# A change to a kernel

A Trainium2 kernel in raw Bass. Each change is traced through the code before it is run; then its result is given, and at the end why.

## The kernel

This version passes the check below. Parts that the changes do not touch are left out, as marked.

~~~python
from contextlib import ExitStack
import numpy as np
import concourse.bass as bass
from concourse import mybir
F32 = mybir.dt.float32
F16 = mybir.dt.float16
I32 = mybir.dt.int32
ALU = mybir.AluOpType
ACT = mybir.ActivationFunctionType
AX = mybir.AxisListType
N = 3125
P = 125
T = N // P
D = 256
KD = D // 128
G = 5
GT = T // G
GN = GT * P
SPLIT = ((0, 3 * P), (3 * P, GN))
LN_EPS = 1e-5
DMA_ROWS = ((0, 112), (112, P))
# ... lines 22 to 58 left out
        self.nc, self.ctx, self.sems = nc, ctx, []
    def sem(self, name):
        self.sems.append(self.nc.alloc_semaphore(name))
        return self.sems[-1]
# ... lines 63 to 66 left out
def sb(nc, ctx, name, shape, dt=F32):
    return ctx.enter_context(nc.sbuf_tensor(name, shape, dt))
# ... lines 69 to 80 left out
    return dict(gpsimd=gpsimd)
class Norm:
    def __init__(self, nc, c, ctx, tag, x, h, gamma=None, beta=None):
# ... lines 84 to 87 left out
        self.seen, self.step, self.root, self.even, self.odd, self.gin, self.affine = (
            c.sem(f"{v}{tag}") for v in ("ln_seen", "ln_step", "ln_root", "ln_even", "ln_odd", "ln_gb", "ln_aff"))
    def phase(self):
        return dict(sync=self.sync, vector=self.vector, scalar=self.scalar)
# ... lines 92 to 98 left out
    def sync(self, sp):
        if self.gamma is not None:
            sp.dma_start(self.gb[:, 0, :], rows(self.gamma, P)).then_inc(self.gin, 16)
            sp.dma_start(self.gb[:, 1, :], rows(self.beta, P)).then_inc(self.gin, 16)
# ... lines 103 to 141 left out
        for s, (lo, hi) in enumerate(SPLIT):
# ... lines 143 to 146 left out
W = 2
SB = 8
# ... lines 149 to 161 left out
        self.size = tuple(min(SB, self.chunks - f) for f in self.first)
        self.batches = tuple((b, min(b + BCOLS, self.cols)) for b in range(0, self.cols, BCOLS))
        self.blocks = tuple((b, min(b + 128, self.cols)) for b in range(0, self.cols, 128))
GRAPH = Edges("_e", 53125, W, 2)
ROUTES = 32768
ROUTER = Edges("_f", -(-ROUTES // P) * P + N, W, 2)
NCH, SLOTS, FIRST, SIZE = GRAPH.chunks, GRAPH.slots, GRAPH.first, GRAPH.size
# ... lines 169 to 174 left out
    def sync(self, sp, raw, done):
        for i, cols in enumerate(self.views):
            for q, (lo, hi) in enumerate(GRAPH.blocks):
                sp.dma_start(raw[0:hi - lo, q, i, :], cols[lo:hi]).then_inc(done, 16)
# ... lines 179 to 188 left out
    def sync(self, sp, raw, done):
        sp.wait_ge(self.looped, 1)
        cut = self.full * P
        q, p = self.full // 128, self.full % 128
        for i in range(2):
            cols = self.index[i][0:cut].rearrange("(c l) -> c l", l=P)
            for b, (lo, hi) in enumerate(self.blocks):
                sp.dma_start(raw[0:hi - lo, b, i, :], cols[lo:hi]).then_inc(done, 16)
            sp.dma_start(raw[p:p + 1, q, i, 0:ROUTES - cut], self.index[i][cut:ROUTES].rearrange("(o l) -> o l", o=1)).then_inc(done, 16)
            sp.dma_start(raw[p + 1:p + 1 + T, q, i, :], self.loops[:, :]).then_inc(done, 16)
# ... lines 199 to 208 left out
    ECOLS, W, NCH, SLOTS, HALF, PARTS, BATCHES, RBLOCKS, e = (
        g.cols, g.w, g.chunks, g.slots, g.half, g.parts, g.batches, g.blocks, g.tag)
# ... lines 211 to 251 left out
    chain = sb(nc, ctx, f"chain{e}", [1, 2, NCH])
# ... lines 253 to 256 left out
    rowd = nc.dram_tensor(f"edge_rows{e}", [3, ECOLS * P], F16, kind="Internal").ap()
    lastd = nc.dram_tensor(f"chunk_last{e}", [NCH, 1], F32, kind="Internal").ap()
# ... lines 259 to 282 left out
        for b, (lo, hi) in enumerate(BATCHES):
# ... lines 284 to 350 left out
        for b, (lo, hi) in enumerate(BATCHES):
# ... lines 352 to 467 left out
        for lo in range(0, NCH, 61):
# ... lines 469 to 493 left out
        for b, (lo, hi) in enumerate(BATCHES):
# ... lines 495 to 497 left out
        for k, (b, lo, hi) in enumerate(subs):
# ... lines 499 to 512 left out
        for b, (lo, hi) in enumerate(BATCHES):
# ... lines 514 to 576 left out
    return dict(sync=sync, gpsimd=gpsimd, tensor=tensor, scalar=scalar, vector=vector)
ROW = 2 * D
ZC = D + 8
CELL = ROW + 8
RING = 16
ERING = 20
LAG = 12
def table_phase(nc, c, ctx, tag, h, w_src, w_val, w_dst, biases, scale, table, ktab, ident, bank, ready, park=None):
    w = sb(nc, ctx, f"w{tag}", [128, KD, ROW])
    wk = sb(nc, ctx, f"wk{tag}", [128, KD, D])
    bias = sb(nc, ctx, f"bias{tag}", [P, 3, D])
    ht = sb(nc, ctx, f"ht{tag}", [128, 2, KD, P])
    out = sb(nc, ctx, f"out{tag}", [P, 4, ROW])
    win, turned, ht_ok, sv_mm, k_mm, sv_ok, k_ok, prep, parked = (
        c.sem(f"{x}{tag}") for x in ("t_w", "t_turn", "t_ht", "t_sv", "t_k", "t_svo", "t_ko", "t_prep", "t_park"))
    kept = [c.sem(f"t_kept{b}{tag}") for b in range(4)]
    nw = 3 + (3 if biases else 0)
    def sync(sp):
        for i, wt in enumerate((w_src, w_val)):
            sp.dma_start(w[:, :, i * D:(i + 1) * D], wt.rearrange("(k p) n -> p k n", p=128)).then_inc(win, 16)
        sp.dma_start(wk[:, :, :], w_dst.rearrange("(k p) n -> p k n", p=128)).then_inc(win, 16)
        if biases:
            for i in range(3):
                sp.dma_start(bias[:, i, :], rows(biases[i], P)).then_inc(win, 16)
        for t in range(T):
            sp.wait_ge(sv_ok, t + 1)
            for r0, r1 in DMA_ROWS:
                sp.dma_start(table[t * P + r0:t * P + r1, :], out[r0:r1, t % 4, :]).then_inc(kept[t % 4], 16)
        if park is not None:
            for r0, r1 in DMA_ROWS:
                sp.dma_start(park[r0:r1], h[r0:r1, :, :].rearrange("p t d -> p (t d)")).then_inc(parked, 16)
            sp.wait_ge(parked, 32)
        for b in range(4):
            sp.wait_ge(kept[b], 32 * len(range(b, T, 4)))
# ... lines 611 to 661 left out
    return dict(sync=sync, tensor=tensor, scalar=scalar, vector=vector)
def edge_phase(nc, c, ctx, tag, table, ktab, agg, order, consts, ident, bank, side=None):
    idx, mask, negr, tile_of, pen = order
    iota, heads = consts
    G = sb(nc, ctx, f"G{tag}", [128, RING, W, CELL])
    E = sb(nc, ctx, f"E{tag}", [128, ERING, P])
    away = sb(nc, ctx, f"away{tag}", [128, 2, P])
    ET = sb(nc, ctx, f"ET{tag}", [P, 2, 128])
# ... lines 670 to 679 left out
     s_frm, s_fr, s_fsm, s_resc, s_keep, s_msg, s_out, s_agg, s_zero) = (c.sem(f"{x}{tag}") for x in (
         "x_abs", "x_e", "x_etm", "x_et", "x_kx", "x_prod", "x_sc", "x_mask", "x_max", "x_stm", "x_fore", "x_top", "x_fpre",
         "x_fade", "x_back", "x_sub", "x_a", "x_frm", "x_fr", "x_fsm", "x_resc", "x_keep", "x_msg", "x_out", "x_agg", "x_zero"))
    landed = [c.sem(f"x_in{r}{tag}") for r in range(RING)]
    pen_in = [c.sem(f"x_pen{r}{tag}") for r in range(2)]
    kx, et_bank, out_bank, st_bank, small = bank[0:2], bank[2], bank[3:5], bank[5:7], bank[7]
# ... lines 686 to 697 left out
    def sync(sp):
        for j in range(len(FIRST)):
            if j >= 2:
                sp.wait_ge(s_top, j - 1)
            n = SIZE[j] * 128 + 1
            sp.dma_start(pens[:, j % 2, 0:n], rows(pen[0, FIRST[j] * 128:FIRST[j] * 128 + n], 8)).then_inc(pen_in[j % 2], 16)
# ... lines 704 to 847 left out
        def rescale(j):
            dve.wait_ge(s_fsm, j)
            dve.wait_ge(s_agg, FIRST[j])
            dve.wait_ge(s_keep, j)
            at = dve.value_load(tile_of[0:1, FIRST[j]:FIRST[j] + 1], min_val=0, max_val=T - 1)
            row = agg[:, bass.ds(at, 1), :].rearrange("p o n -> p (o n)")
            dve.scalar_tensor_tensor(out=row, in0=small[0:P, 0:ZC], scalar=keep[:, j % 2:j % 2 + 1], in1=row, op0=ALU.add,
                                     op1=ALU.mult).then_inc(s_resc, 1)
# ... lines 856 to 880 left out
    def scalar(act):
# ... lines 882 to 900 left out
        def weights(j):
            act.wait_ge(s_sub, j + 1)
            for i, lo, hi in halves(j):
                act.activation(cells(j, lo, hi), score[:, j % 2, lo:hi, :, :], ACT.Exp).then_inc(s_a, 1)
        def fading(j):
            act.wait_ge(s_fpre, j)
            act.activation(fade[:, j % 2:j % 2 + 1], fade[:, j % 2:j % 2 + 1], ACT.Exp).then_inc(s_fade, 1)
# ... lines 908 to 931 left out
    return dict(sync=sync, gpsimd=gpsimd, tensor=tensor, vector=vector, scalar=scalar)
def mix_phase(nc, c, ctx, tag, agg, resid, eps, w_out, ident, bank, park=None):
    rz = sb(nc, ctx, f"rz{tag}", [P, T, 8])
    step, win, turned, out_mm, at_ok, res, home = (
        c.sem(f"{x}{tag}") for x in ("m_step", "m_win", "m_turn", "m_mm", "m_at", "m_res", "m_home"))
    if w_out is not None:
        wo = sb(nc, ctx, f"wo{tag}", [128, KD, D])
        at = sb(nc, ctx, f"at{tag}", [128, 2, KD, P])
    def sync(sp):
        if w_out is not None:
            sp.dma_start(wo[:, :, :], w_out.rearrange("(k p) n -> p k n", p=128)).then_inc(win, 16)
        if park is not None:
            for r0, r1 in DMA_ROWS:
                sp.dma_start(resid[r0:r1, :, :].rearrange("p t d -> p (t d)"), park[r0:r1]).then_inc(home, 16)
    def vector(dve):
        then = in_order(dve, step)
        if w_out is None:
            then(dve.tensor_scalar(rz[:, :, :], agg[:, :, D:ZC], eps, None, ALU.max))
        else:
            then(dve.tensor_scalar(rz[:, :, :], agg[:, :, D:ZC], eps, None, ALU.add))
        then(dve.reciprocal(rz[:, :, :], rz[:, :, :]))
        for lo in range(0, T, 5):
            v = agg[:, lo:lo + 5, 0:D].rearrange("p t (h d) -> p t h d", h=8)
            then(dve.tensor_tensor(v, v, rz[:, lo:lo + 5, :].unsqueeze(3).to_broadcast([P, 5, 8, 32]), ALU.mult))
        if w_out is None:
            then(dve.tensor_tensor(resid[:, :, :], resid[:, :, :], agg[:, :, 0:D], ALU.add))
            return
        dve.wait_ge(home, 32)
        for t in range(T):
            dve.wait_ge(out_mm, t + 1)
            dve.tensor_tensor(resid[:, t, :], resid[:, t, :], bank[2 + t % 2][0:P, 0:D], ALU.add).then_inc(res, 1)
        dve.wait_ge(res, T)
# ... lines 964 to 988 left out
    phase = dict(sync=sync, vector=vector)
    if w_out is not None:
        phase.update(tensor=tensor, scalar=scalar)
# ... lines 992 to 998 left out
        for s, (lo, hi) in enumerate(SPLIT):
            act.wait_ge(turned, 4 * g + 2 * k + s + 1)
            act.copy(ht[:, k, lo:hi], bank[2 * k + s][:, 0:hi - lo]).then_inc(ht_ok, 1)
class FfnWeights:
    def __init__(self, nc, c, ctx, tag, w1, b1, w2, b2, experts, hidden):
        self.nc, self.source, self.E, self.M = nc, (w1, b1, w2, b2), experts, hidden // 128
        self.w1 = sb(nc, ctx, f"w1{tag}", [128, KD, experts, hidden])
        self.w2 = sb(nc, ctx, f"w2{tag}", [128, experts, self.M, D])
        self.b1 = sb(nc, ctx, f"b1{tag}", [128, experts, self.M])
        self.b2 = sb(nc, ctx, f"b2{tag}", [P, experts, D])
        self.loaded = c.sem(f"f_w{tag}")
    def sync(self, sp):
        w1, b1, w2, b2 = self.source
        for e in range(self.E):
            sp.dma_start(self.w1[:, :, e, :], w1[e].rearrange("(k p) n -> p k n", p=128)).then_inc(self.loaded, 16)
            sp.dma_start(self.w2[:, e, :, :], w2[e].rearrange("(m p) n -> p m n", p=128)).then_inc(self.loaded, 16)
            with self.nc.allow_non_contiguous_dma(reason="a bias column, once"):
                sp.dma_start(self.b1[:, e, :], b1[e].rearrange("(m p) -> p m", p=128)).then_inc(self.loaded, 16)
            sp.dma_start(self.b2[:, e, :], rows(b2[e], P)).then_inc(self.loaded, 16)
# ... lines 1018 to 1020 left out
        def sync(sp):
            self.sync(sp)
            self.landed(sp)
        return dict(sync=sync)
def ffn_phase(nc, c, ctx, tag, h, x, weights, func, gate, ident, bank, ready):
    E, M = weights.E, weights.M
    w1s, w2s, b1s, b2s = weights.w1, weights.w2, weights.b1, weights.b2
    hs = sb(nc, ctx, f"hs{tag}", [P, GT, D])
    ht = sb(nc, ctx, f"ht{tag}", [128, KD, GN])
    mid = sb(nc, ctx, f"mid{tag}", [128, M, GN])
    plus = sb(nc, ctx, f"plus{tag}", [P, 2, D])
    (staged, turned, ht_ok, up_mm, up_out, down_mm, down_b, down_out) = (
        c.sem(f"{v}{tag}") for v in ("f_stage", "f_turn", "f_ht", "f_up", "f_mid", "f_down", "f_plus", "f_x"))
# ... lines 1034 to 1073 left out
    def scalar(act):
        if ready is not None:
            weights.landed(act)
        def group(g):
            wait_from(act, up_mm, U * E * g)
            turned_out(act, g, ht, bank, turned, ht_ok)
            for e in range(E):
                wait_from(act, down_mm, GT * (E * g + e))
                for m in range(M):
                    for s, (lo, hi) in enumerate(SPLIT):
                        act.wait_ge(up_mm, U * (E * g + e) + 2 * m + s + 1)
                        act.activation(mid[:, m, lo:hi], bank[(2 * m + s) % 4][:, 0:hi - lo], func,
                                       bias=b1s[:, e, m:m + 1]).then_inc(up_out, 1)
        peeled(act, G, group)
    def vector(dve):
        if ready is not None:
            weights.landed(dve)
        def group(g):
            for e in range(E):
                for j in range(GT):
                    i = e * GT + j
                    n = E * GT * g + i
                    row = x[0:P, bass.ds(g * GT + j, 1), :].rearrange("p o n -> p (o n)")
# ... lines 1097 to 1108 left out
    return dict(gpsimd=gpsimd, tensor=tensor, scalar=scalar, vector=vector)
SH, SG = 8, 64
SI = SH * SG
SM = SI // 128
def slice_phase(nc, c, ctx, tag, h, a, swt, token, norm, ident, ones, bank, ready):
# ... lines 1114 to 1122 left out
    ht = sb(nc, ctx, "ht_s", [128, KD, GN])
# ... lines 1124 to 1131 left out
    def sync(sp):
        sp.dma_start(wfx[:, :, :], a["L0_ffn_W_fx"].rearrange("(k p) n -> p k n", p=128)).then_inc(win, 16)
        sp.dma_start(wx[:, :, :], a["L0_ffn_W_x"].rearrange("(k p) n -> p k n", p=128)).then_inc(win, 16)
        with nc.allow_non_contiguous_dma(reason="a bias column, once"):
            sp.dma_start(bx[:, :], a["L0_ffn_b_x"].rearrange("(m p) -> p m", p=128)).then_inc(win, 16)
        sp.dma_start(bfx[:, :], rows(a["L0_ffn_b_fx"], P)).then_inc(win, 16)
        for i in range(SH):
            sp.dma_start(bsl[:, i * SG:(i + 1) * SG], rows(a["L0_ffn_b_slice"], P)).then_inc(win, 16)
        sp.dma_start(tmp[:, :], rows(a["L0_ffn_temperature"].rearrange("a h b c -> (a h b c)"), P)).then_inc(win, 16)
        sp.wait_ge(wz, 1)
        for i in range(2):
            sp.dma_start(wsl[64 * i:64 * i + 64, 64 * i:64 * i + 64], a["L0_ffn_W_slice"]).then_inc(win, 16)
# ... lines 1144 to 1201 left out
    def scalar(act):
        act.wait_ge(win, 16 * 15)
        def group(g):
# ... lines 1205 to 1207 left out
            for m in range(SM):
                for s, (lo, hi) in enumerate(SPLIT):
                    n = 2 * m + s
                    act.wait_ge(xm_mm, 8 * g + n + 1)
                    act.activation(xm[:, m, lo:hi], bank[n % 4][:, 0:hi - lo], ACT.Identity,
                                   bias=bx[:, m:m + 1]).then_inc(xm_out, 1)
# ... lines 1214 to 1271 left out
    return dict(sync=sync, gpsimd=gpsimd, tensor=tensor, scalar=scalar, vector=vector)
def token_phase(nc, c, ctx, a, token, norm, mix, ident, bank):
# ... lines 1274 to 1284 left out
    win, wz, step, mm_ok, act_ok = (c.sem(f"t_{v}") for v in ("win", "wz", "step", "mm", "act"))
    halves = ((0, 64), (64, 128))
    def sync(sp):
        sp.wait_ge(wz, 2)
        for i, w in enumerate(("L0_ffn_W_q", "L0_ffn_W_k", "L0_ffn_W_v")):
            for lo, hi in halves:
                sp.dma_start(w3[lo:hi, i, lo:hi], a[w]).then_inc(win, 16)
        sp.dma_start(wo[:, :, :], a["L0_ffn_W_out"].rearrange("(m p) n -> p m n", p=128)).then_inc(win, 16)
# ... lines 1293 to 1304 left out
        for lo, hi in halves:
# ... lines 1306 to 1318 left out
        for lo, hi in halves:
# ... lines 1320 to 1328 left out
        for lo, hi in halves:
# ... lines 1330 to 1340 left out
    def tensor(pe):
# ... lines 1342 to 1356 left out
        pe.wait_ge(step, 20)
        for m in range(SM):
            mm = pe.transpose(bank[5][:, m * 128:(m + 1) * 128], attb[:, m, :], ident[:, :])
        mm.then_inc(mm_ok, 1)
        pe.wait_ge(step, 21)
        four(6, lambda m: qkv[:, 2, m, :], lambda m: attt[:, m, :])
        pe.wait_ge(step, 22)
        for m in range(SM):
            pe.matmul(bank[m][:, 0:D], outt[:, m, :], wo[:, m, :], start=True, stop=True).then_inc(mm_ok, 1)
    return dict(sync=sync, gpsimd=gpsimd, tensor=tensor, scalar=scalar, vector=vector)
def spread_phase(nc, c, ctx, a, swt, mix, x, bank):
    part = sb(nc, ctx, "part_s", [128, SM, GN])
    bo = sb(nc, ctx, "bo", [P, D])
    plus = sb(nc, ctx, "plus_s", [P, 2, D])
    win, staged, mm_ok, added, out = (c.sem(f"o_{v}") for v in ("win", "stage", "mm", "add", "out"))
    def sync(sp):
        sp.dma_start(bo[:, :], rows(a["L0_ffn_b_out"], P)).then_inc(win, 16)
    def gpsimd(pool):
        def group(g):
            for j in range(GT):
                wait_from(pool, mm_ok, (GT * (g - 1) + j + 1))
                pool.tensor_copy(part[:, :, j * P:(j + 1) * P], swt[:, :, bass.ds(g * GN + j * P, P)]).then_inc(staged, 1)
        peeled(pool, G, group)
    def tensor(pe):
        def group(g):
            for j in range(GT):
                pe.wait_ge(staged, GT * g + j + 1)
                wait_from(pe, added, GT * (g - 1) + j + 1)
                for m in range(SM):
                    mm = pe.matmul(bank[j][0:P, 0:D], part[:, m, j * P:(j + 1) * P], mix[:, m, :], start=(m == 0), stop=(m == SM - 1))
                mm.then_inc(mm_ok, 1)
        peeled(pe, G, group)
    def vector(dve):
        dve.wait_ge(win, 16)
        def group(g):
            for j in range(GT):
                n = GT * g + j
                row = x[0:P, bass.ds(n, 1), :].rearrange("p o n -> p (o n)")
                dve.wait_ge(mm_ok, n + 1)
                dve.tensor_tensor(plus[:, j % 2, :], bank[j][0:P, 0:D], bo[:, :], ALU.add).then_inc(added, 1)
                dve.wait_ge(added, n + 1)
                dve.tensor_tensor(row, row, plus[:, j % 2, :], ALU.add).then_inc(out, 1)
                dve.wait_ge(out, n + 1)
        peeled(dve, G, group)
    return dict(sync=sync, gpsimd=gpsimd, tensor=tensor, vector=vector)
RH, RE = 4, 4
RF = RH * RE
RA = RH
RC = RA + RF
RZ = RF + RH
# ... lines 1407 to 1416 stand in the diff
        c.sem(f"r_{v}") for v in ("win", "turn", "ht", "mm", "out", "step", "kept"))
    def sync(sp):
        sp.dma_start(wg[:, :, :], a["L1_ffn_W_gat"].rearrange("(k p) n -> p k n", p=128)).then_inc(win, 16)
        for i, v in enumerate(("L1_ffn_att_src", "L1_ffn_att_dst")):
            sp.dma_start(att[:, i, :], rows(a[v].rearrange("h e -> (h e)"), P)).then_inc(win, 16)
        sp.wait_ge(step, 2)
        for r0, r1 in DMA_ROWS:
            with nc.allow_non_contiguous_dma(reason="80 bytes of a node"):
                sp.dma_start(rtable.rearrange("(t p) n -> p t n", p=P)[r0:r1], own[r0:r1, :, :]).then_inc(kept, 16)
        sp.wait_ge(kept, 32)
    def tensor(pe):
        def turn(t):
            ready(pe, t)
            if t >= 2:
                pe.wait_ge(ht_ok, t - 1)
# ... lines 1432 to 1435 left out
        turn(0)
        for t in range(T):
            if t + 1 < T:
                turn(t + 1)
            pe.wait_ge(ht_ok, t + 1)
# ... lines 1441 to 1454 stand in the diff
        for t in range(T):
            dve.wait_ge(mm_ok, t + 1)
            dve.tensor_copy(own[:, t, RA:RC], bank[2 + t % 2][0:P, 0:RF]).then_inc(out, 1)
        dve.wait_ge(out, T)
        for i, to in enumerate((own[:, :, 0:RA], adst[:, :, :])):
# ... lines 1460 to 1466 stand in the diff
    NS = len(FIRST)
    G = sb(nc, ctx, "G_r", [128, NCH, W, RCELL])
    E = sb(nc, ctx, "E_r", [128, ROUTE_E, P])
    away = sb(nc, ctx, "away_r", [128, 2, P])
    ET = sb(nc, ctx, "ET_r", [P, 2, 128])
# ... lines 1472 to 1476 left out
    pens = sb(nc, ctx, "pens_r", [RH, 2, SB * 128 + 1])
    fade = sb(nc, ctx, "fade_r", [RH, 2])
    frow = sb(nc, ctx, "frow_r", [1, 2, RZ])
    (s_abs, s_e, s_etm, s_et, s_kx, s_sc, s_stm, s_fore, s_top, s_fpre, s_fade, s_back, s_sub, s_a, s_frm, s_fr, s_fsm,
     s_resc, s_keep, s_msg, s_out, s_agg, s_zero) = (c.sem(f"y_{x}") for x in (
         "abs", "e", "etm", "et", "kx", "sc", "stm", "fore", "top", "fpre", "fade", "back", "sub", "a", "frm", "fr", "fsm",
# ... lines 1483 to 1489 stand in the diff
        n = SIZE[j]
        return tuple((i, lo, min(lo + 4, n)) for i, lo in enumerate(range(0, n, 4)))
# ... lines 1492 to 1502 stand in the diff
                pool.wait_ge(landed[n % IN_FLIGHT], 16 * W * (n // IN_FLIGHT))
                pool.wait_ge(s_kx, n - IN_FLIGHT + 1)
            for i in range(W):
                pool.indirect_dma_start(G[:, n, i, 0:RC], None, rtable, bass.IndirectOffsetOnAxis(
                    ap=idx[:, W * n + i:W * n + i + 1], axis=0)).then_inc(landed[n % IN_FLIGHT], 16)
    def tensor(pe):
        def turn(n):
            pe.wait_ge(s_e, n + 1)
            if n >= 1:
                pe.wait_ge(s_et, n)
            pe.transpose(et_bank[0:P, 0:128], E[:, n % ROUTE_E, :], ident[:, :]).then_inc(s_etm, 1)
        def spread(n):
            j, i = n // SB, n % SB
            pe.wait_ge(s_et, n + 1)
            if i == 0 and j >= 2:
                pe.wait_ge(s_sc, 4 * (j - 2) + 1)
            at = pe.value_load(tile_of[0:1, n:n + 1], min_val=0, max_val=T - 1)
            pe.matmul(kx[j % 2][:, i * RH:(i + 1) * RH], ET[:, n % 2, :], adst[:, bass.ds(at, 1), :].rearrange("p o n -> p (o n)"),
                      start=True, stop=True).then_inc(s_kx, 1)
        def gather(j):
            pe.wait_ge(s_msg, j + 1)
            if j >= 2:
                pe.wait_ge(s_agg, end(j - 2))
            for i in range(SIZE[j]):
                n = FIRST[j] + i
                for k in range(W):
                    mm = pe.matmul(out_bank[j % 2][0:P, i * RZ:(i + 1) * RZ], E[:, n % ROUTE_E, :], G[:, n, k, RA:RCELL],
                                   start=(k == 0), stop=(k == W - 1))
                mm.then_inc(s_out, 1)
        def columns(j):
            pe.wait_ge(s_sc, 4 * (j + 1))
            if j >= 1:
                pe.wait_ge(s_fore, fores(j - 1))
            for i in range(SIZE[j]):
                mm = pe.transpose(st_bank[i // 4][0:RH, (i % 4) * 128:(i % 4 + 1) * 128], most[:, i, :], ident[:, :])
            mm.then_inc(s_stm, 1)
        def back(j):
            pe.wait_ge(s_top, j + 1)
            if j >= 1:
                pe.wait_ge(s_sub, j)
            if j >= 2:
                pe.wait_ge(s_resc, j - 1)
            for i in range(SIZE[j]):
                mm = pe.transpose(small[:, i * RH:(i + 1) * RH], top[:, i * 128:(i + 1) * 128], ident[0:RH, 0:RH])
            mm.then_inc(s_back, 1)
        def fade_row(j):
            pe.wait_ge(s_fade, j)
            pe.wait_ge(s_sub, j + 1)
            pe.matmul(small[0:1, 0:RZ], fade[:, j % 2:j % 2 + 1], heads[:, :], start=True, stop=True).then_inc(s_frm, 1)
# ... lines 1552 to 1576 stand in the diff
            n, lo = SIZE[j], FIRST[j]
            for i in range(lo, end(j)):
                dve.wait_ge(landed[i % IN_FLIGHT], 16 * W * (i // IN_FLIGHT + 1))
            dve.wait_ge(s_kx, end(j))
            if j >= 2:
                dve.wait_ge(s_a, j - 1)
            sc = score[:, j % 2, 0:n, :, :]
            dve.tensor_tensor(sc, G[:, lo:lo + n, :, 0:RA], kx[j % 2][:, 0:n * RH].rearrange("p (c h) -> p c h", c=n).unsqueeze(2)
                              .to_broadcast([128, n, W, RH]), ALU.add).then_inc(s_sc, 1)
            dve.wait_ge(s_sc, 4 * j + 1)
            flat = sc.rearrange("p c w h -> p (c w) h")
            dve.tensor_tensor(flat, flat, mask[:, W * lo:W * (lo + n)].unsqueeze(2).to_broadcast([128, W * n, RH]), ALU.add).then_inc(s_sc, 1)
            dve.wait_ge(s_sc, 4 * j + 2)
            dve.scalar_tensor_tensor(out=flat, in0=flat, scalar=0.2, in1=flat, op0=ALU.mult, op1=ALU.max).then_inc(s_sc, 1)
            dve.wait_ge(s_sc, 4 * j + 3)
            if j >= 1:
                dve.wait_ge(s_stm, j)
            dve.tensor_tensor(most[:, 0:n, :], sc[:, :, 0, :], sc[:, :, 1, :], ALU.max).then_inc(s_sc, 1)
        def forward(j):
# ... lines 1596 to 1599 left out
            for i, lo, hi in halves(j):
# ... lines 1601 to 1605 left out
                dve.tensor_tensor_scan(fore[:, j % 2, lo * 128:hi * 128], pens[:, j % 2, lo * 128:hi * 128],
                                       st_bank[i][0:RH, 0:(hi - lo) * 128], start, ALU.add, ALU.max).then_inc(s_fore, 1)
# ... lines 1608 to 1623 left out
        def shift(j):
            n = SIZE[j]
            dve.wait_ge(s_back, j + 1)
            sc = score[:, j % 2, 0:n, :, :]
            dve.tensor_tensor(sc, sc, small[:, 0:n * RH].rearrange("p (c h) -> p c h", c=n).unsqueeze(2).to_broadcast([128, n, W, RH]),
                              ALU.subtract).then_inc(s_sub, 1)
        def message(j):
# ... lines 1631 to 1634 left out
            dve.tensor_tensor(v, v, by.unsqueeze(3).to_broadcast([128, W * n, RH, RE]), ALU.mult).then_inc(s_msg, 1)
        def collect(j):
            for i in range(SIZE[j]):
                n = FIRST[j] + i
                dve.wait_ge(s_out, end(j))
                if n >= 1:
                    dve.wait_ge(s_agg, n)
                at = dve.value_load(tile_of[0:1, n:n + 1], min_val=0, max_val=T - 1)
                row = agg[:, bass.ds(at, 1), :].rearrange("p o n -> p (o n)")
                dve.tensor_tensor(row, row, out_bank[j % 2][0:P, i * RZ:(i + 1) * RZ], ALU.add).then_inc(s_agg, 1)
        def rescale(j):
            dve.wait_ge(s_fsm, j)
            dve.wait_ge(s_agg, FIRST[j])
            dve.wait_ge(s_keep, j)
            at = dve.value_load(tile_of[0:1, FIRST[j]:FIRST[j] + 1], min_val=0, max_val=T - 1)
            row = agg[:, bass.ds(at, 1), :].rearrange("p o n -> p (o n)")
            dve.scalar_tensor_tensor(out=row, in0=small[0:P, 0:RZ], scalar=keep[:, j % 2:j % 2 + 1], in1=row, op0=ALU.add,
                                     op1=ALU.mult).then_inc(s_resc, 1)
# ... lines 1653 to 1672 stand in the diff
        then(dve.tensor_tensor(mean[:, :, :].rearrange("p t (h e) -> p t h e", h=RH), agg[:, :, 0:RF].rearrange("p t (h e) -> p t h e", h=RH),
                               agg[:, :, RF:RZ].unsqueeze(3).to_broadcast([P, T, RH, RE]), ALU.mult))
    def scalar(act):
        def distance(n):
            if n >= 2:
                act.wait_ge(s_e, n - 1)
            act.activation(away[:, n % 2, :], iota[:, 0:P], ACT.Abs, bias=negr[:, n:n + 1]).then_inc(s_abs, 1)
        def one_hot(n):
            act.wait_ge(s_abs, n + 1)
            if n >= ROUTE_E:
                act.wait_ge(s_out, n - ROUTE_E + 1)
            act.activation(E[:, n % ROUTE_E, :], away[:, n % 2, :], ACT.Relu, bias=1.0, scale=-1.0).then_inc(s_e, 1)
        def turned(n):
            act.wait_ge(s_etm, n + 1)
            if n >= 2:
                act.wait_ge(s_kx, n - 1)
            j = n // SB
            if n % SB == 0 and j >= 1:
                if j >= 3:
# ... lines 1692 to 1698 stand in the diff
        def fading(j):
            act.wait_ge(s_fpre, j)
            act.activation(fade[:, j % 2:j % 2 + 1], fade[:, j % 2:j % 2 + 1], ACT.Exp).then_inc(s_fade, 1)
        def fade_out(j):
            act.wait_ge(s_frm, j)
# ... lines 1704 to 1731 stand in the diff
    sq = sb(nc, ctx, "sq_g", [P, T, RF])
    st = sb(nc, ctx, "st_g", [P, 4, T])
    s = sb(nc, ctx, "s_g", [P, T, RE])
    ex = sb(nc, ctx, "ex_g", [P, T, RE])
    rank = sb(nc, ctx, "rank_g", [P, T, RE])
    more = sb(nc, ctx, "more_g", [P, T])
    win, step, act_ok = c.sem("g_win"), c.sem("g_step"), c.sem("g_act")
    def sync(sp):
        for i, v in enumerate(("L1_ffn_b_gat", "L1_ffn_ln_gamma", "L1_ffn_ln_beta")):
            sp.dma_start(vec[:, i, :], rows(a[v], P)).then_inc(win, 16)
    def vector(dve):
        n = [0]
        def then(ins):
            n[0] += 1
            ins.then_inc(step, 1)
            dve.wait_ge(step, n[0])
        def row(i):
# ... lines 1749 to 1784 left out
        then(dve.tensor_reduce(st[:, 0, :], ex[:, :, :], AX.X, ALU.add))
        then(dve.reciprocal(st[:, 1, :], st[:, 0, :]))
        then(dve.tensor_tensor(gate[:, :].rearrange("p (t e) -> p t e", t=T), ex[:, :, :], col(1, RE), ALU.mult))
    def scalar(act):
        act.wait_ge(step, 7)
# ... lines 1790 to 1796 stand in the diff
    def gpsimd(pool):
        if iota is not None:
            pool.iota(iota[:, :], pattern=[[1, P]], base=0, channel_multiplier=0, allow_small_or_imprecise_dtypes=True)
        pool.memset(heads[:, :], 1.0).then_inc(made, 1)
        pool.wait_ge(made, 1)
# ... lines 1802 to 1806 left out
    def sync(sp):
        sp.wait_ge(made, 3)
        sp.dma_start(pen[0:1, chunks * 128:chunks * 128 + 1], heads[0:1, cut:cut + 1]).then_inc(sent, 16)
        sp.wait_ge(sent, 16)
    return dict(gpsimd=gpsimd, sync=sync)
def program(nc, a, out, stop=99):
    ctx = ExitStack()
    with ctx:
        c = Chip(nc, ctx)
        bank = [ps(nc, ctx, f"bank{i}", [128, 512])[:, :] for i in range(8)]
        ident = sb(nc, ctx, "ident", [128, 128])
        ones = sb(nc, ctx, "ones", [128, 128])
        heads = sb(nc, ctx, "heads", [8, ZC])
        iota = sb(nc, ctx, "iota_d", [128, P])
        heads_r = sb(nc, ctx, "heads_r", [RH, RZ])
# ... lines 1822 to 1827 stand in the diff
        negr = sb(nc, ctx, "negr", [128, NCH])
        tile_of = sb(nc, ctx, "tile_of", [1, NCH], I32)
        pen = nc.dram_tensor("pen", [1, NCH * 128 + 1], F32, kind="Internal").ap()
        table = nc.dram_tensor("table", [N, ROW], F32, kind="Internal").ap()
        park = nc.dram_tensor("park", [P, T * D], F32, kind="Internal").ap()
        order = (idx, mask, negr, tile_of, pen)
# ... lines 1834 to 1839 left out
        X = sb(nc, ctx, "X", [P, T, D])
        x_in = c.sem("x_in")
        def load_x(sp):
            for r0, r1 in DMA_ROWS:
                sp.dma_start(X[r0:r1, :, :], a["x"].rearrange("(t p) d -> p t d", p=P)[r0:r1]).then_inc(x_in, 16)
            sp.wait_ge(x_in, 32)
        run_block(nc, c, dict(sync=load_x))
# ... lines 1847 to 1849 left out
        with ExitStack() as g:
            agg = sb(nc, g, "agg", [P, T, ZC])
            ktab = sb(nc, g, "ktab", [P, T, D])
            with ExitStack() as e:
                H = sb(nc, e, "H0", [P, T, D])
                norm = Norm(nc, c, e, "0", X, H)
# ... lines 1856 to 1863 left out
        with ExitStack() as g:
            swt = sb(nc, g, "swt", [128, SM, N])
            mix = sb(nc, g, "mix", [128, SM, D])
            with ExitStack() as e:
                token = sb(nc, e, "token", [128, SI])
                norm = sb(nc, e, "norm", [128, SM])
                with ExitStack() as f:
                    H = sb(nc, f, "Hs", [P, T, D])
# ... lines 1872 to 1880 left out
        with ExitStack() as g:
            agg = sb(nc, g, "agg1", [P, T, ZC])
# ... lines 1883 to 1890 left out
            with ExitStack() as e:
                H = sb(nc, e, "H1", [P, T, D])
                norm = Norm(nc, c, e, "h", X, H)
                run_block(nc, c, norm.phase(), tables(e, 0, H, norm))
            layer(1, ktab, agg)
            with ExitStack() as e:
                H = sb(nc, e, "H2", [P, T, D])
                norm = normed(e, 0, H)
                run_block(nc, c, mixed(e, 0, H), norm.phase(), tables(e, 1, H, norm))
            layer(2, ktab, agg)
            with ExitStack() as e:
                def one(v):
                    return v.rearrange("(o a) b -> o a b", o=1) if len(v.shape) == 2 else v.rearrange("(o a) -> o a", o=1)
                H = sb(nc, e, "H3", [P, T, D])
                norm = normed(e, 1, H)
                weights = FfnWeights(nc, c, e, "_d", one(a["L1_gnn_w1"]), one(a["L1_gnn_b1"]), one(a["L1_gnn_w2"]),
                                     one(a["L1_gnn_b2"]), 1, 1024)
                run_block(nc, c, mixed(e, 1, H), norm.phase(), dict(sync=weights.sync),
                          ffn_phase(nc, c, e, "_d", H, X, weights, ACT.Relu, None, ident, bank, norm.ready))
        if stop <= 5:
            return store(nc, c, X, out)
# ... lines 1912 to 1933 stand in the diff
        for r0, r1 in DMA_ROWS:
            sp.dma_start(out.rearrange("(t p) d -> p t d", p=P)[r0:r1], X[r0:r1, :, :]).then_inc(done, 16)
        sp.wait_ge(done, 32)
    run_block(nc, c, dict(sync=sync))
def kernel(**inputs):
# ... lines 1939 to 1952 left out
~~~

## The check

Each version is built for the chip and then run in the instruction-level simulator with its race detector on. The run must end, and the outputs must be finite and agree with the reference within bounds. A version can fail by a data race, a semaphore race, a deadlock, NaN or inf, wrong values, a read of memory that it has not written, or a refusal by the build. The simulator fills memory that was never written with NaN and refuses most reads of bytes that still belong to an earlier tile.

## Change 1, to the kernel above

~~~diff
--- before.py
+++ after.py
@@ -1407,10 +1407,10 @@
 RCELL = RC + RH
 ROUTE_E = 32
 IN_FLIGHT = 16
-def route_table_phase(nc, c, ctx, h, a, rtable, adst, ident, bank, ready):
+YRING = 4
+def route_table_phase(nc, c, ctx, h, ht, a, rtable, adst, ident, bank, ready):
     wg = sb(nc, ctx, "wg", [128, KD, RF])
     att = sb(nc, ctx, "att_r", [P, 2, RF])
-    ht = sb(nc, ctx, "ht_r", [128, 2, KD, P])
     own = sb(nc, ctx, "own_r", [P, T, RC])
     prod = sb(nc, ctx, "prod_r", [P, T, RF])
     win, turned, ht_ok, mm_ok, out, step, kept = (
@@ -1441,14 +1441,12 @@
             if t >= 2:
                 pe.wait_ge(out, t - 1)
             for k in range(KD):
-                mm = pe.matmul(bank[2 + t % 2][0:P, 0:RF], ht[:, t % 2, k, :], wg[:, k, :], start=(k == 0), stop=(k == KD - 1))
+                mm = pe.matmul(bank[2 + t % 2][0:P, 0:RF], ht[:, k, t * P:(t + 1) * P], wg[:, k, :], start=(k == 0), stop=(k == KD - 1))
             mm.then_inc(mm_ok, 1)
     def scalar(act):
         for t in range(T):
             act.wait_ge(turned, t + 1)
-            if t >= 2:
-                act.wait_ge(mm_ok, t - 1)
-            act.copy(ht[:, t % 2, :, :], bank[t % 2][:, 0:KD * P].rearrange("p (k n) -> p k n", k=KD)).then_inc(ht_ok, 1)
+            act.copy(ht[:, :, t * P:(t + 1) * P], bank[t % 2][:, 0:KD * P].rearrange("p (k n) -> p k n", k=KD)).then_inc(ht_ok, 1)
     def vector(dve):
         then = in_order(dve, step)
         dve.wait_ge(win, 48)
@@ -1460,7 +1458,7 @@
             then(dve.tensor_tensor(prod[:, :, :], own[:, :, RA:RC], att[:, i, :].unsqueeze(1).to_broadcast([P, T, RF]), ALU.mult))
             then(dve.tensor_reduce(to, prod[:, :, :].rearrange("p t (h e) -> p t h e", h=RH), AX.X, ALU.add))
     return dict(sync=sync, tensor=tensor, scalar=scalar, vector=vector)
-def route_phase(nc, c, ctx, g, rtable, adst, agg, mean, order, consts, ident, bank):
+def route_phase(nc, c, ctx, g, rtable, adst, agg, mean, order, consts, ident, bank, ht, weights, ydram):
     idx, mask, negr, tile_of, pen = order
     iota, heads = consts
     NCH, FIRST, SIZE, W = g.chunks, g.first, g.size, g.w
@@ -1483,7 +1481,24 @@
          "resc", "keep", "msg", "out", "agg", "zero"))
     landed = [c.sem(f"y_in{r}") for r in range(IN_FLIGHT)]
     pen_in = [c.sem(f"y_pen{r}") for r in range(2)]
-    kx, et_bank, out_bank, st_bank, small = bank[0:2], bank[2], bank[3:5], bank[5:7], bank[7]
+    kx = [bank[0][:, 32 * i:32 * i + 32] for i in range(2)]
+    et_bank, small = bank[0][:, 128:256], bank[0][:, 256:288]
+    out_bank = [bank[1][:, 256 * i:256 * i + 256] for i in range(2)]
+    st_bank, up_bank = bank[2:4], bank[4:7]
+    down_bank = [bank[7][:, 256 * i:256 * i + 256] for i in range(2)]
+    mid = sb(nc, ctx, "mid_x", [128, weights.M, GN])
+    y = sb(nc, ctx, "y_x", [P, YRING, D])
+    up_mm, up_out, down_mm, y_ok = (c.sem(f"y_{x}") for x in ("up", "mid", "down", "plus"))
+    kept = [c.sem(f"y_kept{r}") for r in range(YRING)]
+    UNITS, UP, PARTS = T // GT * RE, 2 * weights.M, weights.M + GT
+    downs = [u * GT + k for u in range(UNITS) for k in range(GT)]
+    def at_step(j, i):
+        return (FIRST[j] if j < NS else NCH + (j - NS) * SB) + i
+    def length(j):
+        return SIZE[j] if j < NS else SB
+    def down_by(n):
+        u, k = divmod(min(n, UNITS * PARTS - 1), PARTS)
+        return u * GT + max(0, k - weights.M + 1)
     def end(j):
         return FIRST[j] + SIZE[j]
     def halves(j):
@@ -1492,11 +1507,22 @@
     def fores(j):
         return sum(len(halves(i)) for i in range(j + 1))
     def sync(sp):
+        def keep_rows(lo, hi):
+            for d in range(lo, hi):
+                u, k = divmod(d, GT)
+                t, e = (u // RE) * GT + k, u % RE
+                sp.wait_ge(y_ok, d + 1)
+                for r0, r1 in DMA_ROWS:
+                    sp.dma_start(ydram[t * P + r0:t * P + r1, e * D:(e + 1) * D], y[r0:r1, d % YRING, :]).then_inc(kept[d % YRING], 16)
         for j in range(NS):
             if j >= 2:
                 sp.wait_ge(s_top, j - 1)
             n = SIZE[j] * 128 + 1
             sp.dma_start(pens[:, j % 2, 0:n], rows(pen[0, FIRST[j] * 128:FIRST[j] * 128 + n], RH)).then_inc(pen_in[j % 2], 16)
+            keep_rows(down_by(at_step(j, -1)) if j else 0, down_by(at_step(j, SIZE[j] - 1)))
+        keep_rows(down_by(NCH - 1), len(downs))
+        for b in range(YRING):
+            sp.wait_ge(kept[b], 32 * len(range(b, len(downs), YRING)))
     def gpsimd(pool):
         for n in range(NCH):
             if n >= IN_FLIGHT:
@@ -1552,25 +1578,52 @@
         def fade_rows(j):
             pe.wait_ge(s_fr, j)
             pe.matmul(small[0:P, 0:RZ], E[0:1, FIRST[j] % ROUTE_E, :], frow[:, j % 2, :], start=True, stop=True).then_inc(s_fsm, 1)
+        def up(u, m):
+            lo_t = (u // RE) * GN
+            for s, (lo, hi) in enumerate(SPLIT):
+                q = UP * u + 2 * m + s
+                if q >= 3:
+                    pe.wait_ge(up_out, q - 2)
+                for k in range(KD):
+                    mm = pe.matmul(up_bank[q % 3][:, 0:hi - lo], weights.w1[:, k, u % RE, m * 128:(m + 1) * 128],
+                                   ht[:, k, lo_t + lo:lo_t + hi], start=(k == 0), stop=(k == KD - 1))
+                mm.then_inc(up_mm, 1)
+        def down(u, k):
+            d = u * GT + k
+            pe.wait_ge(up_out, UP * (u + 1))
+            if d >= 2:
+                pe.wait_ge(y_ok, d - 1)
+            for m in range(weights.M):
+                mm = pe.matmul(down_bank[d % 2][0:P, 0:D], mid[:, m, k * P:(k + 1) * P], weights.w2[:, u % RE, m, :],
+                               start=(m == 0), stop=(m == weights.M - 1))
+            mm.then_inc(down_mm, 1)
+        def expert(n):
+            u, k = divmod(n, PARTS)
+            if k < weights.M:
+                up(u, k)
+            else:
+                down(u, k - weights.M)
         turn(0)
         for j in range(NS + 2):
-            size = SIZE[j] if j < NS else SB
+            size = length(j)
             chain = 1 <= j <= NS
             for i in range(size):
-                n = j * SB + i
+                n = at_step(j, i)
                 if n + 1 < NCH:
                     turn(n + 1)
                 if n < NCH:
                     spread(n)
+                if n < UNITS * PARTS:
+                    expert(n)
                 if chain and i == 0:
                     columns(j - 1)
                 if i == 1 and 2 <= j:
                     gather(j - 2)
                 if chain and i == min(4, size - 1):
                     back(j - 1)
-                if chain and j >= 2 and i == min(5, size - 1):
+                if chain and j >= 2 and i == min(6, size - 1):
                     fade_row(j - 1)
-                if chain and j >= 2 and i == min(6, size - 1):
+                if chain and j >= 2 and i == min(7, size - 1):
                     fade_rows(j - 1)
     def vector(dve):
         def scores(j):
@@ -1653,20 +1706,35 @@
             dve.wait_ge(s_resc, j)
         then = in_order(dve, s_zero)
         then(dve.memset(agg[:, :, :], 0.0))
+        added = [0]
+        def plus_up_to(j, i):
+            while added[0] < down_by(at_step(j, min(i, length(j) - 1))):
+                d = added[0]
+                dve.wait_ge(down_mm, d + 1)
+                if d >= YRING:
+                    dve.wait_ge(kept[d % YRING], 32 * (d // YRING))
+                dve.tensor_tensor(y[:, d % YRING, :], down_bank[d % 2][0:P, 0:D], weights.b2[:, (d // GT) % RE, :], ALU.add).then_inc(y_ok, 1)
+                added[0] += 1
         for j in range(NS + 2):
             if 1 <= j <= NS:
                 scores(j - 1)
             if j >= 2:
                 message(j - 2)
+            plus_up_to(j, 0)
             if 1 <= j <= NS:
                 forward(j - 1)
+            plus_up_to(j, 1)
+            if 1 <= j <= NS:
                 backward(j - 1)
             if j >= 2:
                 collect(j - 2)
+            plus_up_to(j, 3)
             if 1 <= j <= NS:
                 shift(j - 1)
-                if j >= 2:
-                    rescale(j - 1)
+            plus_up_to(j, 5)
+            if 2 <= j <= NS:
+                rescale(j - 1)
+            plus_up_to(j, 7)
         dve.wait_ge(s_agg, NCH)
         then(dve.tensor_scalar(agg[:, :, RF:RZ], agg[:, :, RF:RZ], 1e-16, None, ALU.add))
         then(dve.reciprocal(agg[:, :, RF:RZ], agg[:, :, RF:RZ]))
@@ -1692,7 +1760,9 @@
                     act.wait_ge(s_resc, j - 2)
                 act.activation(keep[:, j % 2:j % 2 + 1], et_bank[0:P, 0:1], ACT.Identity, bias=1.0, scale=-1.0).then_inc(s_keep, 1)
             act.copy(ET[:, n % 2, :], et_bank[0:P, 0:128]).then_inc(s_et, 1)
-        def weights(j):
+        def fade_weights(j):
+            if j:
+                fading(j)
             act.wait_ge(s_sub, j + 1)
             n, lo = SIZE[j], FIRST[j]
             act.activation(G[:, lo:lo + n, :, RC:RCELL], score[:, j % 2, 0:n, :, :], ACT.Exp).then_inc(s_a, 1)
@@ -1704,28 +1774,37 @@
             if j >= 3:
                 act.wait_ge(s_fsm, j - 2)
             act.copy(frow[:, j % 2, :], small[0:1, 0:RZ]).then_inc(s_fr, 1)
+        def middle(n):
+            u, m = divmod(n, PARTS)
+            for s, (lo, hi) in enumerate(SPLIT):
+                q = UP * u + 2 * m + s
+                act.wait_ge(up_mm, q + 1)
+                if u:
+                    act.wait_ge(down_mm, GT * u)
+                act.activation(mid[:, m, lo:hi], up_bank[q % 3][:, 0:hi - lo], ACT.Gelu,
+                               bias=weights.b1[:, u % RE, m:m + 1]).then_inc(up_out, 1)
         for n in range(4):
             distance(n)
             if n >= 1:
                 one_hot(n - 1)
         turned(0)
         for j in range(NS + 2):
-            size = SIZE[j] if j < NS else SB
+            size = length(j)
             chain = 1 <= j <= NS
             for i in range(size):
-                n = j * SB + i
+                n = at_step(j, i)
                 if n + 1 < NCH:
                     turned(n + 1)
                 if n + 4 < NCH:
                     distance(n + 4)
                 if n + 3 < NCH:
                     one_hot(n + 3)
-                if chain and j >= 2 and i == min(4, size - 1):
-                    fading(j - 1)
-                if chain and j >= 2 and i == min(5, size - 1):
+                if chain and i == min(5, size - 1):
+                    fade_weights(j - 1)
+                if n < UNITS * PARTS and n % PARTS < weights.M:
+                    middle(n)
+                if chain and j >= 2 and i == min(6, size - 1):
                     fade_out(j - 1)
-                if chain and i == min(6, size - 1):
-                    weights(j - 1)
     return dict(sync=sync, gpsimd=gpsimd, tensor=tensor, vector=vector, scalar=scalar)
 def gate_phase(nc, c, ctx, a, agg, gate):
     vec = sb(nc, ctx, "vec_g", [P, 3, RF])
@@ -1790,7 +1869,44 @@
         act.activation(st[:, 2, :], st[:, 1, :], ACT.Sqrt).then_inc(act_ok, 1)
         act.wait_ge(step, 13 + RE * (1 + 2 * (RE - 2)) + 3)
         act.activation(ex[:, :, :], s[:, :, :], ACT.Exp).then_inc(act_ok, 1)
-    return dict(sync=sync, vector=vector, scalar=scalar)
+    def done(eng):
+        eng.wait_ge(step, 13 + RE * (1 + 2 * (RE - 2)) + 7)
+    return dict(sync=sync, vector=vector, scalar=scalar, done=done)
+def combine_phase(nc, c, ctx, x, ydram, gate, gated, out):
+    y = sb(nc, ctx, "y_c", [P, 2, GT, RE * D])
+    arrived = [c.sem(f"c_in{b}") for b in range(2)]
+    done, stored = c.sem("c_done"), c.sem("c_out")
+    def sync(sp):
+        def fetch(g):
+            if g >= 2:
+                sp.wait_ge(done, GT * RE * (g - 1))
+            for j in range(GT):
+                t = g * GT + j
+                for r0, r1 in DMA_ROWS:
+                    sp.dma_start(y[r0:r1, g % 2, j, :], ydram[t * P + r0:t * P + r1, :]).then_inc(arrived[g % 2], 16)
+        fetch(0)
+        for g in range(G):
+            if g + 1 < G:
+                fetch(g + 1)
+            sp.wait_ge(done, GT * RE * (g + 1))
+            for r0, r1 in DMA_ROWS:
+                sp.dma_start(out.rearrange("(t p) d -> p t d", p=P)[r0:r1, g * GT:(g + 1) * GT, :],
+                             x[r0:r1, g * GT:(g + 1) * GT, :]).then_inc(stored, 16)
+        sp.wait_ge(stored, 32 * G)
+    def vector(dve):
+        n = 0
+        gated(dve)
+        for g in range(G):
+            dve.wait_ge(arrived[g % 2], 32 * GT * (g // 2 + 1))
+            for e in range(RE):
+                for j in range(GT):
+                    t = g * GT + j
+                    if e:
+                        dve.wait_ge(done, n - GT + 1)
+                    dve.scalar_tensor_tensor(out=x[:, t, :], in0=y[:, g % 2, j, e * D:(e + 1) * D], scalar=gate[:, t * RE + e:t * RE + e + 1],
+                                             in1=x[:, t, :], op0=ALU.mult, op1=ALU.add).then_inc(done, 1)
+                    n += 1
+    return dict(sync=sync, vector=vector)
 def heads_phase(c, heads, count, width, iota, pen, chunks):
     made, sent = c.sem(f"h_made{count}"), c.sem(f"h_sent{count}")
     cut = count * width
@@ -1822,6 +1938,7 @@
         route_order = (sb(nc, ctx, "idx_f", [128, ROUTER.slots], I32), sb(nc, ctx, "mask_f", [128, ROUTER.slots]),
                        sb(nc, ctx, "negr_f", [128, ROUTER.chunks]), sb(nc, ctx, "tile_f", [1, ROUTER.chunks], I32),
                        nc.dram_tensor("pen_f", [1, ROUTER.chunks * 128 + 1], F32, kind="Internal").ap())
+        ydram = nc.dram_tensor("expert_rows", [N, RE * D], F32, kind="Internal").ap()
         rtable = nc.dram_tensor("rtable", [N, RC], F32, kind="Internal").ap()
         idx = sb(nc, ctx, "idx", [128, SLOTS], I32)
         mask = sb(nc, ctx, "mask", [128, SLOTS])
@@ -1912,22 +2029,21 @@
         with ExitStack() as g:
             gate = sb(nc, g, "gate", [P, T * RE])
             mean = sb(nc, g, "mean_r", [P, T, RF])
-            H = sb(nc, g, "Hr", [P, T, D])
+            HT = sb(nc, g, "HT", [128, KD, N])
             weights = FfnWeights(nc, c, g, "_x", a["L1_ffn_W1"], a["L1_ffn_b1"], a["L1_ffn_W2"], a["L1_ffn_b2"], RE, 512)
             with ExitStack() as e:
                 adst = sb(nc, e, "adst", [P, T, RH])
                 with ExitStack() as f:
+                    H = sb(nc, f, "Hr", [P, T, D])
                     norm = Norm(nc, c, f, "r", X, H)
-                    run_block(nc, c, norm.phase(), route_table_phase(nc, c, f, H, a, rtable, adst, ident, bank, norm.ready),
+                    run_block(nc, c, norm.phase(), route_table_phase(nc, c, f, H, HT, a, rtable, adst, ident, bank, norm.ready),
                               weights.ahead())
                 with ExitStack() as f:
                     run_block(nc, c, route_phase(nc, c, f, ROUTER, rtable, adst, sb(nc, f, "agg_r", [P, T, RZ]), mean, route_order,
-                                                 (iota, heads_r), ident, bank))
+                                                 (iota, heads_r), ident, bank, HT, weights, ydram))
             with ExitStack() as e:
-                run_block(nc, c, gate_phase(nc, c, e, a, mean, gate))
-            with ExitStack() as e:
-                run_block(nc, c, ffn_phase(nc, c, e, "_x", H, X, weights, ACT.Gelu, gate, ident, bank, None))
-        store(nc, c, X, out)
+                gates = gate_phase(nc, c, e, a, mean, gate)
+                run_block(nc, c, gates, combine_phase(nc, c, e, X, ydram, gate, gates["done"], out))
 def store(nc, c, X, out):
     done = c.sem("done")
     def sync(sp):
~~~

### Trace

Step 1. The hunks in order.
- Constants: YRING = 4. `route_table_phase` takes `ht` as an argument and drops its own `ht_r`.
- Its matmul reads `ht[:, k, t * P:(t + 1) * P]`. The ACT copy writes that slice and loses its `mm_ok` wait.
- `route_phase` signature: `ht`, `weights`, `ydram` are added.
- PSUM layout: `kx`, `et_bank` and `small` all go to bank 0, both `out_bank` halves to bank 1, `st_bank` to 2 and 3, `up_bank` to 4 to 6, both `down_bank` halves to bank 7. New `mid_x`, `y_x`, semaphores y_up, y_mid, y_down, y_plus, y_kept0 to 3.
- SP: `keep_rows` writes `y` to `ydram`.
- PE: `up`, `down`, `expert`; `fade_row` and `fade_rows` move to i = 6 and 7.
- DVE: `plus_up_to` is woven into the loop.
- ACT: `fade_weights` and `middle`.
- `gate_phase` returns `done`; `combine_phase` is new.
- `program`: `HT` replaces the outer `H`, `ydram` is allocated, and the last FFN block and `store` give way to `combine_phase`.

Step 2. Route table. Is dropping the `mm_ok` wait safe? Each t now has its own slice: t = 0 is 0:125, t = 24 is 3000:3125, inside N = 3125. Nothing overwrites a slice, and PE still has `pe.wait_ge(ht_ok, t + 1)`. The transpose bank t % 2 is refilled only after `pe.wait_ge(ht_ok, t - 1)`. The wait had guarded slot reuse only, and that reuse is gone.

Step 3. Expert schedule. UNITS = 5*4 = 20, M = 4, PARTS = 9, so steps 0 to 179 carry experts. The step range is NCH + 16. `Edges` is left out, so NCH is not printed; about 165 (36000/256 plus one per tile) gives 181 steps, just enough. n = 0..3 are ups, n = 4..8 downs; n = 179 gives u = 19, k = 8 and `down_by` = 95 + 5 = 100, equal to `len(downs)`.

Step 4. Expert rings. Up: q waits for `up_out` q-2, so q = 3 waits for 1, meaning bank slot 0 has been read. `middle` waits for `down_mm` GT*u before overwriting `mid`: u = 1 waits for 5. Down waits for `y_ok` d-1: d = 2 waits for 1, half 0 free. DVE slot reuse: d = 4 waits for `kept[0]` at 32, from d = 0's two DMAs. The next DMAs on that slot come only after `y_ok` 5, so no other increment can meet the wait. These values agree.

Step 5. Do the interleaved waits form a cycle? At iteration j, DVE runs scores and message, then waits for downs through step (j,0), which PE issues before `columns(j - 1)`. Forward needs those columns. `plus_up_to(j, 1)` needs step 1, and gather comes after that. Backward feeds `s_top`, which back at i = 4 awaits. `plus_up_to(j, 3)` precedes shift, and shift needs back at i = 4. ACT at i = 5 waits for `s_sub`, after shift. A down at i = 7 needs at most step 5's addition, done by `plus_up_to(j, 5)` before rescale waits for `fade_rows` at i = 7. `turned(8j)` at ACT step (j-1,7) waits for `s_resc` j-2, which needs `fade_rows(j-2)` at PE (j-1,7); that PE step needs only ACT work through step 6. SP's `keep_rows` for j follows a pen wait for `s_top` j-1, met in DVE iteration j-1. No cycle in the printed lines. With a last group of 5, the min() forms keep the order back, fade_row, fade_rows at i = 4.

Step 6. Accumulation bits in shared banks. A `first_mm` clears the bits of the whole bank, so can one group break another? In bank 1, each gather group is two adjacent matmuls, k = 0 then 1; in bank 7 the four of a down are adjacent. Bank 0 has only single-shot writes. No open group shares a bank, so sums survive.

Step 7. Is anything ordering two engines inside bank 0? `et_bank` is columns 128:256, `kx[0]` 0:32, `kx[1]` 32:64, `small` 256:288, all on quadrants shared by their users. First trip on PE: `turn(0)`; then at n = 0 `turn(1)`, which waits for `s_et` 1 and writes `et_bank` with `s_etm` 2. PE goes straight to `spread(0)`: `pe.wait_ge(s_et, n + 1)` is `s_et` >= 1, already met. Its matmul writes `kx[0][:, 0:4]` in bank 0. Meanwhile ACT in `turned(1)` has `act.wait_ge(s_etm, n + 1)`, i.e. 2, and copies `et_bank[0:P, 0:128]`, also bank 0. Its extra wait applies only for n >= 2 and asks `s_kx` n-1, an older spread. So ACT's read of bank 0 and PE's write of bank 0 are unordered both ways. The bytes are disjoint.

Step 8. The Trainium skill, on the PSUM page, states that a TensorE write and a ScalarE or VectorE access to one bank and 32-partition quadrant at once raises PSUM_COLLISION even at disjoint columns, that the hardware does not arbitrate, and that readers get wrong data. The removed line `kx, et_bank, out_bank, st_bank, small = bank[0:2], bank[2], ...` kept these in different banks, so the waits never had to cover this pair.

Step 9. The same pattern in a middle trip. `scores(0)` on DVE waits for `s_kx` 8 and reads `kx[0]`; PE at n = 8 issues `turn(9)`, gated only by `s_e` 10 and `s_et` 9, into bank 0. Nothing waits for `s_sc` there; `spread` waits for it only with i == 0 and j >= 2. Also, `shift` reads `small` while turns and spreads write bank 0. In bank 7, `down(0, 1)` writes half 1 while DVE adds from half 0: d = 1 has no `y_ok` wait, and later d needs only d-1. In bank 1, gather(j) waits for `s_agg` of j-2, so it may write one half while collect(j-1) reads the other.

Step 10. Remaining places. `combine_phase`: fetch(2) waits for `done` 20, slot 0 free; each fetch adds 160 to `arrived`, matching `32 * GT * (g // 2 + 1)`; adds to one row wait for `done` n-4; stores wait for 20(g+1). The gate's step total of 40 rests on left-out lines and is not decided here. HT at 25000 bytes replaces H at 25600, `mid_x` adds 10000 and `y_x` 4096 during routing; small growth.

Step 11. Weighing. Bytes, counters and rings hold in the printed lines. What remains is the unordered access of two engines to one PSUM bank, first between `spread(0)` and `turned(1)`, repeated at nearly every chunk. The values would come out right if banks were independent per column, so the doubt left is whether the check sees banks or only bytes. Forecast: a PSUM bank conflict in bank 0, reported as a data race.

Verdict before the run: it fails with a data race (chance of passing: 36 in 100).

### Result

The version failed with a data race.

~~~text
PsumBankConflict: PSUM bank conflict (core 0): PE WRITE(bank0) and the earlier Activation READ(bank0) both use PSUM bank 0, partitions 0-31, and nothing orders them: the earlier instruction is Activation instruction #3847 and engine PE is only synchronized with Activation instructions through #3846.
Prior Instruction I-72964 : ACT TensorCopy wait:S[y_etm]>=2 out=[dt.float32@ET_r_set+128:[[256, 125], [1, 128]]] in=[dt.float32@bank0_set+128:[[512, 125], [1, 128]]]  update:S[y_et]++1
Current Instruction I-79762 :  PE Matmult out=[dt.float32@bank0_set:[[512, 128], [1, 4]]] in=[dt.float32@adst_set:R[PE_tmp_79760][[100, 125], [1, 4]], dt.float32@ET_r_set:[[256, 125], [1, 128]]] start_tensor_calc=True stop_tensor_calc=True tile_size=(128, 128) tile_position=(0, 0)  update:S[y_kx]++1
~~~

## Trying a fix

Step 7 found it: the ACT `TensorCopy` waiting for y_etm 2 is `turned(1)`, and the PE `Matmult` on columns 0 to 3 of bank0 is `spread(0)`. Step 9 names the same slip in banks 0, 1 and 7. Engines need separate banks, or waits covering every use of a shared one.

~~~diff
--- before.py
+++ after.py
@@ -1483,7 +1483,7 @@
     pen_in = [c.sem(f"y_pen{r}") for r in range(2)]
     kx = [bank[0][:, 32 * i:32 * i + 32] for i in range(2)]
-    et_bank, small = bank[0][:, 128:256], bank[0][:, 256:288]
-    out_bank = [bank[1][:, 256 * i:256 * i + 256] for i in range(2)]
-    st_bank, up_bank = bank[2:4], bank[4:7]
+    et_bank, small = bank[1], bank[4]
+    out_bank = [bank[2][:, 256 * i:256 * i + 256] for i in range(2)]
+    st_bank, up_bank = bank[2:4], bank[5:7]
     down_bank = [bank[7][:, 256 * i:256 * i + 256] for i in range(2)]
     mid = sb(nc, ctx, "mid_x", [128, weights.M, GN])
@@ -1541,6 +1541,6 @@
             j, i = n // SB, n % SB
             pe.wait_ge(s_et, n + 1)
-            if i == 0 and j >= 2:
-                pe.wait_ge(s_sc, 4 * (j - 2) + 1)
+            if i == 0 and j >= 1:
+                pe.wait_ge(s_sc, 4 * (j - 1) + 1)
             at = pe.value_load(tile_of[0:1, n:n + 1], min_val=0, max_val=T - 1)
             pe.matmul(kx[j % 2][:, i * RH:(i + 1) * RH], ET[:, n % 2, :], adst[:, bass.ds(at, 1), :].rearrange("p o n -> p (o n)"),
@@ -1548,6 +1548,7 @@
         def gather(j):
             pe.wait_ge(s_msg, j + 1)
-            if j >= 2:
-                pe.wait_ge(s_agg, end(j - 2))
+            pe.wait_ge(s_fore, fores(min(j + 1, NS - 1)))
+            if j >= 1:
+                pe.wait_ge(s_agg, end(j - 1))
             for i in range(SIZE[j]):
                 n = FIRST[j] + i
@@ -1560,4 +1561,6 @@
             if j >= 1:
                 pe.wait_ge(s_fore, fores(j - 1))
+            if j >= 2:
+                pe.wait_ge(s_agg, end(j - 2))
             for i in range(SIZE[j]):
                 mm = pe.transpose(st_bank[i // 4][0:RH, (i % 4) * 128:(i % 4 + 1) * 128], most[:, i, :], ident[:, :])
@@ -1583,8 +1586,8 @@
             for s, (lo, hi) in enumerate(SPLIT):
                 q = UP * u + 2 * m + s
-                if q >= 3:
-                    pe.wait_ge(up_out, q - 2)
+                if q >= 2:
+                    pe.wait_ge(up_out, q - 1)
                 for k in range(KD):
-                    mm = pe.matmul(up_bank[q % 3][:, 0:hi - lo], weights.w1[:, k, u % RE, m * 128:(m + 1) * 128],
+                    mm = pe.matmul(up_bank[q % 2][:, 0:hi - lo], weights.w1[:, k, u % RE, m * 128:(m + 1) * 128],
                                    ht[:, k, lo_t + lo:lo_t + hi], start=(k == 0), stop=(k == KD - 1))
                 mm.then_inc(up_mm, 1)
@@ -1592,6 +1595,6 @@
             d = u * GT + k
             pe.wait_ge(up_out, UP * (u + 1))
-            if d >= 2:
-                pe.wait_ge(y_ok, d - 1)
+            if d >= 1:
+                pe.wait_ge(y_ok, d)
             for m in range(weights.M):
                 mm = pe.matmul(down_bank[d % 2][0:P, 0:D], mid[:, m, k * P:(k + 1) * P], weights.w2[:, u % RE, m, :],
@@ -1732,5 +1735,5 @@
             if 1 <= j <= NS:
                 shift(j - 1)
-            plus_up_to(j, 5)
+            plus_up_to(j, 6)
             if 2 <= j <= NS:
                 rescale(j - 1)
@@ -1782,5 +1785,5 @@
                 if u:
                     act.wait_ge(down_mm, GT * u)
-                act.activation(mid[:, m, lo:hi], up_bank[q % 3][:, 0:hi - lo], ACT.Gelu,
+                act.activation(mid[:, m, lo:hi], up_bank[q % 2][:, 0:hi - lo], ACT.Gelu,
                                bias=weights.b1[:, u % RE, m:m + 1]).then_inc(up_out, 1)
         for n in range(4):
~~~

`et_bank` and `small` get banks 1 and 4, the ups banks 5 and 6. In banks 0, 2 and 7 every PE write now waits for the DVE reads. The new risk is a cycle: a down at i = 7 needs step 6's addition, so `plus_up_to(j, 6)` puts it before `rescale`. `gather` waits for `forward`, which needs the columns of step 0. The order traced is acyclic for groups of 5 or 8; left-out lines and later phases keep some doubt. Chance of passing: 83 in 100.

The patched version passed the check.

The pass confirms the new bank layout and its waits together; no hunk ran alone, and the patched version was not run on a chip. "Step 9 names the same slip in banks 0, 1 and 7" is wrong for bank 1, whose halves were already ordered. The fault is cured, with two redundant `s_agg` waits, in `gather` and `columns`. Given up: the third up bank, PE filling one half of `kx` or `down_bank` during a read of the other, and `gather` running while `forward` reads `st_bank`, since `out_bank` now shares bank 2 with it.

## Why change 1 failed

The deciding rule is on the PSUM page of the Trainium skill, and the message applies it: two engines must be ordered per bank and 32-partition quadrant, not per address. Before the change `bank[0:2]` held `kx` and `bank[2]` held `et_bank`, so this pair never met.

By that page a chip would be harmed whenever the two accesses overlap (PSUM_COLLISION, wrong data read); not run.

The trace in hindsight. The forecast was right. Step 7 decided it and step 8 gave the rule.

Step 9 is false on bank 1: "it may write one half while collect(j-1) reads the other". `gather(j)` also waits for `s_msg` j+1. `message(j)` runs in DVE iteration j+2, after `rescale(j)` in iteration j+1 waited for `s_agg` at `FIRST[j]`, which is end(j-1). So `collect(j-1)` is finished.

Step 9's bank 7 pair stands by the code, though the message does not name it; the patched version has `pe.wait_ge(y_ok, d)`. Its scores and turn pair is gone too, since `kx` and `et_bank` no longer share a bank.

The result settles step 11's doubt: the check sees banks. Step 3's NCH of about 165 was a guess on left-out lines.

To carry over. When a change packs PSUM tiles that had their own banks into one bank, list every pair of engines touching that bank and quadrant and find a wait ordering each pair, even where the columns are disjoint. Before calling a pair unordered, count the order that a wait on a later instruction in the other engine's queue brings, as `s_msg` does for `gather`.
